# A change to a kernel

A Trainium2 kernel in raw Bass. Each change is traced through the code before it is run; then its result is given, and at the end why.

## The inputs

From the reference program:

~~~python
kernel_name = 'mk_seq_postln_d2_jaxref_r8_927d2f'
~~~

The reference program's inputs, by name, type and shape:

~~~text
L0_attn_x: float32 [4, 512, 256]
L0_attn_wq: float32 [256, 2048]
L0_attn_w_down: float32 [256, 128]
L0_attn_w_up: float32 [128, 4096]
L0_attn_wo: float32 [2048, 256]
L0_ffn_W_router: float32 [256, 8]
L0_ffn_W_gate: float32 [256, 688]
L0_ffn_W_up: float32 [256, 688]
L0_ffn_W_down: float32 [688, 256]
L0_ffn_sA_gate: float32 [256, 8]
L0_ffn_sB_gate: float32 [8, 688]
L0_ffn_sA_up: float32 [256, 8]
L0_ffn_sB_up: float32 [8, 688]
L0_ffn_sA_down: float32 [688, 8]
L0_ffn_sB_down: float32 [8, 256]
L0_ffn_A_gate: float32 [8, 256, 8]
L0_ffn_B_gate: float32 [8, 8, 688]
L0_ffn_A_up: float32 [8, 256, 8]
L0_ffn_B_up: float32 [8, 8, 688]
L0_ffn_A_down: float32 [8, 688, 8]
L0_ffn_B_down: float32 [8, 8, 256]
L0_ffn_expert_bias: float32 [8]
L1_attn_Wq: float32 [256, 2048]
L1_attn_Wk: float32 [256, 2048]
L1_attn_Wv: float32 [256, 2048]
L1_attn_Wo: float32 [2048, 256]
L1_attn_bo: float32 [256]
L1_ffn_gate_w: float32 [64, 256]
L1_ffn_w_gate: float32 [64, 256, 176]
L1_ffn_w_up: float32 [64, 256, 176]
L1_ffn_w_down: float32 [64, 176, 256]
L1_ffn_sw_gate: float32 [256, 352]
L1_ffn_sw_up: float32 [256, 352]
L1_ffn_sw_down: float32 [352, 256]
~~~

## The kernel

This version passes the check below. Parts that the changes do not touch are left out, as marked.

~~~python
from contextlib import ExitStack
import numpy as np
import concourse.bass as bass
from concourse import mybir
ALU = mybir.AluOpType
ACT = mybir.ActivationFunctionType
AX_X = mybir.AxisListType.X
F32 = mybir.dt.float32
F32R = mybir.dt.float32r
BF16 = mybir.dt.bfloat16
U32 = mybir.dt.uint32
P = 128
BATCH, T, D = 4, 512, 256
# ... lines 14 to 19 left out
STEPS = 2 * BATCH
EPS = 1e-5
F0, E0, R0 = 688, 8, 8
NL = (1 + E0) * R0
NA = E0 + 2 * NL
NX, NB = 80, 104
FT0 = 6
F0S = [(i * 128, 128) for i in range(4)] + [(512, 112), (624, 64)]
M0 = 128
LB = 2 * F0 + F0S[-1][1]
# ... lines 30 to 45 left out
def program(nc, io, out):
    ctx = ExitStack()
    with ctx:
# ... lines 49 to 55 left out
        def place(name, kb, shape, dt=F32):
            with ExitStack() as stack:
                if kb:
                    stack.enter_context(nc.sbuf_tensor(name + "_below", [P, int(kb * 256)], F32))
                return stack.enter_context(nc.sbuf_tensor(name, shape, dt))
# ... lines 61 to 64 left out
        ebias = place("ebias", 17.5, [P, E0])
# ... lines 66 to 91 left out
        probs = [place(f"probs{i}", 154 + 5 * i, [P, 10 * P]) for i in range(2)]
        pT = place("pT", 164, [P, TPB - 1, T], F32R)
        pT_low = place("pT_low", 191, [P, TPB - 1, T], F32R)
        pT_end = place("pT_end", 207, [P, P])
# ... lines 96 to 102 stand in the diff
        dn_high = [place(f"dn_high{j}", at, [M0, FT0 // 2, D + NL], F32R) for j, at in enumerate((198.6875, 150))]
        ldn = place("ldn", 140, [NL, D])
        gu = [place(f"gu{h}", 20 + 11 * h, [P, KD, 2 * F0], F32R) for h in range(2)]
        lb_wide = place("lb_wide", 42, [P, LB], F32R)
        lb_rest = place("lb_rest", 47.625, [NB, LB], F32R)
        la = [place(f"la{h}", 53.25 + 1.25 * h, [P, KD, NA], F32R) for h in range(2)]
        x1T = [[place(f"x1T{i}{h}", at + 4 * h, [P, KD, T], F32R) for h in range(2)] for i, at in enumerate((60, 102))]
        xaT_wide = place("xaT_wide", 68, [P, 2, T], F32R)
        xaT_rest = place("xaT_rest", 56, [NB, 2, T], F32R)
# ... lines 112 to 114 left out
        hid_high = [place(f"hid_high{j}", at, [M0, 2, T], F32R) for j, at in enumerate((170, 186, 154))]
        haT = place("haT", 88, [NL, T])
        xa = place("xa", 90, [P, TPB, 2 * NX])
        ha = place("ha", 92.5, [P, TPB, NL])
# ... lines 119 to 123 left out
        sig = place("sig", 99, [P, TPB, E0])
        biased = place("biased", 99.25, [P, TPB, E0])
# ... lines 126 to 128 left out
        one0 = place("one0", 100.25, [P, TPB, E0])
        one1 = place("one1", 100.5, [P, TPB, E0])
        picked = place("picked", 100.75, [P, TPB, E0])
        den = place("den", 101, [P, TPB])
        wexp = place("wexp", 101.25, [P, TPB, 1 + E0])
        wnext = place("wnext", 101.5, [P, TPB, 1 + E0])
        x2 = [place(f"x2{h}", 158 + 16 * h, [P, TILES, D], F32R) for h in range(2)]
        CH = 4 * P
# ... lines 137 to 145 left out
        wk3_later = [place(f"wk3_later{h}", at, [P, CHUNKS - 1, KD, CH], F32R) for h, at in enumerate((190, 98))]
        x2T = [[place(f"x2T{b}{h}", at + 4 * h, [P, KD, T], F32R) for h in range(2)] for b, at in enumerate((60, 20, 28, 36))]
# ... lines 148 to 162 left out
        x3T = [[place(f"x3T{i}{h}", a, [P, KD, T], F32R) for h, a in enumerate(at)]
               for i, at in enumerate(((100, 117), (109, 113), (32, 36), (48, 52)))]
        rows = [place(f"rows{i}", at, [P, TPB, ROW]) for i, at in enumerate((61, 56, 104, 40))]
# ... lines 166 to 185 left out
        same = place("same", 40, [P, GROUPS, P], F32R)
# ... lines 187 to 189 left out
        onehot = [place(f"onehot{h}", at, [P, TOK], F32R) for h, at in enumerate((32, 76))]
# ... lines 191 to 211 left out
        eg = [place(f"eg{i}", at, [P, 4, 2, 2, I1]) for i, at in enumerate(EXPERTS_AT)]
        ed = [place(f"ed{i}", at + 11, [IH, 4, 2, D]) for i, at in enumerate(EXPERTS_AT)]
# ... lines 214 to 217 left out
        ones = place("ones", 19, [P, 1])
        x_in = [sem(f"x_in{b}") for b in range(BATCH)]
        wd_loaded, wvo_loaded = sem("wd_loaded"), sem("wvo_loaded")
        wq_loaded, wk_loaded = sem("wq_loaded"), sem("wk_loaded")
        zeroed, consts_ready = sem("zeroed"), sem("consts_ready")
# ... lines 223 to 229 stand in the diff
        wv_turned, wvT_ready, u_ready, u_copied = sem("wv_turned"), sem("wvT_ready"), sem("u_ready"), sem("u_copied")
        wq_hi, wq_lo, wk_hi, wk_lo = sem("wq_hi"), sem("wq_lo"), sem("wk_hi"), sem("wk_lo")
        proj_ready, products_ready, roped = sem("proj_ready"), sem("products_ready"), sem("roped")
        scores_ready, negmax_ready, probs_ready = sem("scores_ready"), sem("negmax_ready"), sem("probs_ready")
# ... lines 234 to 271 left out
        ksb_ready, kv_ready, kvhi_ready, kvlo_ready = (
            sem("ksb_ready"), sem("kv_ready"), sem("kvhi_ready"), sem("kvlo_ready"))
        qk_ready, norm_ready, kvo_ready = sem("qk_ready"), sem("norm_ready"), sem("kvo_ready")
        qt_ready, qnhi_ready, qnlo_ready, kvohi_ready, kvolo_ready = (
            sem("qt_ready"), sem("qnhi_ready"), sem("qnlo_ready"), sem("kvohi_ready"), sem("kvolo_ready"))
# ... lines 277 to 283 stand in the diff
        var_ready, rstd_ready = sem("var_ready"), sem("rstd_ready")
        x1_ready, x1_turned, x1hi_ready, x1lo_ready = sem("x1_ready"), sem("x1_turned"), sem("x1hi_ready"), sem("x1lo_ready")
        logits_ready, sig_ready, xa_ready, xa_turned = sem("logits_ready"), sem("sig_ready"), sem("xa_ready"), sem("xa_turned")
        xahi_ready, xalo_ready = sem("xahi_ready"), sem("xalo_ready")
        gate_ready, gated_ready, hid_ready = sem("gate_ready"), sem("gated_ready"), sem("hid_ready")
        down_ready, ha_ready, ha_turned, haT_ready, ffn_ready = (
            sem("down_ready"), sem("ha_ready"), sem("ha_turned"), sem("haT_ready"), sem("ffn_ready"))
        ffn_added = sem("ffn_added")
        wo3_hi, wo3_hi_first = chi_ready, BATCH
# ... lines 293 to 298 stand in the diff
        x_dram = io["L0_attn_x"].rearrange("b (i p) d -> b p i d", p=P)
        out_dram = out.rearrange("b (i p) d -> b p i d", p=P)
        wq_dram = io["L0_attn_wq"].rearrange("(k p) n -> p k n", p=P)
        wup_dram = io["L0_attn_w_up"].rearrange("p (h w d) -> p h w d", w=2, d=DH)
        wo_dram = io["L0_attn_wo"].rearrange("(h p) n -> p h n", p=DH)
# ... lines 304 to 313 left out
        down_dram = io["L1_ffn_w_down"].rearrange("x (p k) n -> p x (k n)", k=2)
        def wait_rows(engine, b):
            engine.wait_ge(rows_stored[b], rows_stored_first[b] + (48 if b == 0 else 32))
        def wait_gathered(engine, quarters):
            for q in quarters:
# ... lines 319 to 325 stand in the diff
            return 6 if b else 0
        def xa_bank(b):
            return 4 if b else 5
        OUT_TILES = (2, 3, 0, 1)
# ... lines 330 to 333 left out
        def _(sp):
# ... lines 335 to 343 left out
            sp.dma_start(rope[:], io["rope"].rearrange("w p t -> p w t")).then_inc(rope_loaded, 16)
# ... lines 345 to 348 left out
            sp.wait_ge(out_ready, 2 * STEPS * (PAIRS - 2))
            f, size = F0S[-1]
            gate_dram, up_dram = (io["L0_ffn_W_" + name].rearrange("(k p) n -> p k n", p=P) for name in ("gate", "up"))
            sp.dma_start(gu_in[:, :, 0:F0], gate_dram).then_inc(gu_loaded, 16)
# ... lines 353 to 366 stand in the diff
                    sp.dma_start(la_in[:, :, at:at + R0], io["L0_ffn_sA_" + name].rearrange("(k p) n -> p k n", p=P)).then_inc(la_loaded, 16)
# ... lines 368 to 373 stand in the diff
                             io["L0_ffn_W_down"][inner, :].rearrange("(i p) n -> p i n", p=size)).then_inc(dn_loaded, 16)
                sp.dma_start(dn[0:size, lo:hi, D:D + R0],
                             io["L0_ffn_sA_down"][inner, :].rearrange("(i p) n -> p i n", p=size)).then_inc(dn_loaded, 16)
                for i in range(lo, hi):
                    sp.dma_start(dn[0:size, i, D + R0:D + NL].rearrange("p (e r) -> p e r", r=R0),
                                 io["L0_ffn_A_down"][:, F0S[i][0]:F0S[i][0] + size, :].rearrange("e p r -> p e r")).then_inc(dn_loaded, 16)
            sp.dma_start(ebias[:], io["L0_ffn_expert_bias"].rearrange("(a e) -> a e", a=1).broadcast_to([P, E0])).then_inc(la_loaded, 16)
            w3 = {n: io["L1_attn_W" + n].rearrange("(k p) n -> p k n", p=P) for n in "qkv"}
            wo3_dram = io["L1_attn_Wo"].rearrange("(j p) n -> p j n", p=P)
            sp.wait_ge(roped, 4 * STEPS * PAIRS)
            load_small()
            sp.dma_start(bo_sb[:], io["L1_attn_bo"].rearrange("(a e) -> a e", a=1).broadcast_to([P, D])).then_inc(dn_loaded, 16)
            sp.wait_ge(acc_added, 4 * STEPS * PAIRS)
            sp.dma_start(ldn[0:R0, :], io["L0_ffn_sB_down"]).then_inc(dn_loaded, 16)
            sp.dma_start(ldn[R0:NL, :], io["L0_ffn_B_down"].rearrange("e r n -> (e r) n")).then_inc(dn_loaded, 16)
            def load_chunk(c):
                cols = bass.ds(c * CH, CH)
                wait_past(sp, wq3_ready, PPC * c)
                sp.dma_start(wq3_in[:], w3["q"][:, :, cols]).then_inc(wq3_loaded, 16)
                wait_past(sp, wv3_ready, c)
                sp.dma_start(wv3_in[:], w3["v"][:, :, cols]).then_inc(wv3_loaded, 16)
                sp.dma_start(wv_end[:], io["L1_attn_Wv"][D - 1:D, cols].broadcast_to([P, CH])).then_inc(wv3_loaded, 16)
# ... lines 396 to 398 left out
                sp.dma_start(wk3_in[:], w3["k"][:, :, cols]).then_inc(wk3_loaded, 16)
            def load_key_sums(n, half):
# ... lines 401 to 403 left out
                sp.dma_start(ksb[half][:], ks_dram[half:half + 1, :].broadcast_to([P, CH])).then_inc(ksb_ready, 16)
# ... lines 405 to 417 left out
            for w, name in enumerate(("gate", "up")):
                sp.dma_start(sw_in[:, :, w, :], io["L1_ffn_sw_" + name].rearrange("(k p) n -> p k n", p=P)).then_inc(sw_loaded, 16)
            sp.dma_start(gw_in[:], io["L1_ffn_gate_w"]).then_inc(sw_loaded, 16)
            sp.dma_start(swd[:, 0, :], io["L1_ffn_sw_down"][0:118, :]).then_inc(sw_loaded, 16)
            sp.dma_start(swd[0:117, 1:3, :], io["L1_ffn_sw_down"][118:352, :].rearrange("(i p) n -> p i n", p=117)).then_inc(sw_loaded, 16)
            load_key_sums(BLOCKS - 1, (BATCH - 1) % 2)
            def load_hidden(s):
                i = s % RING
                for w, name in enumerate(("gate", "up")):
                    sp.dma_start(eg[i][:, :, w, :, :].rearrange("p x k n -> p x (k n)"),
                                 io["L1_ffn_w_" + name].rearrange("x (p k) n -> p x (k n)", k=2)[:, 4 * s:4 * s + 4, :]).then_inc(e_loaded[i], 16)
            def load_down(s):
                i = s % RING
                for lo, hi in ((0, 80), (80, IH)):
                    sp.dma_start(ed[i][lo:hi].rearrange("p x k n -> p x (k n)"),
                                 down_dram[lo:hi, 4 * s:4 * s + 4, :]).then_inc(e_loaded[i], 16)
# ... lines 434 to 461 left out
            for lo in (0, TPB // 2):
                hi = lo + TPB // 2
                sp.wait_ge(last_done, last_done_first + hi)
                sp.dma_start(out_dram[BATCH - 1][:, lo:hi, :], fin[:, (BATCH - 1) * TPB + lo:(BATCH - 1) * TPB + hi, :]).then_inc(stored, 16)
            sp.wait_ge(stored, 16 * (BATCH + 1))
        @block.gpsimd
        def _(pool):
            nc.gpsimd.memset(ident[:], 0.0).then_inc(zeroed, 1)
            nc.gpsimd.memset(causal[:], 0.0).then_inc(zeroed, 1)
            nc.gpsimd.memset(ones[:], 1.0).then_inc(consts_ready, 1)
# ... lines 472 to 479 left out
            def rotate(dst, b, idx, parity, scores_before):
# ... lines 481 to 484 left out
                for h in range(2):
                    r = slice(64 * h, 64 * h + 64)
                    nc.gpsimd.tensor_tensor(dst[0:64, h, b, :], byc[r, 0, :], bys[r, 1, :],
                                            ALU.subtract).then_inc(roped, 1)
# ... lines 489 to 493 left out
            def weights_rest(o, whole, hi, turned, ready, count, signal):
                pool.wait_ge(roped, 4 * turned)
                pool.wait_ge(ready, count)
                nc.gpsimd.tensor_tensor(o, whole, hi.bitcast(F32), ALU.subtract).then_inc(signal, 1)
                pool.wait_ge(signal, count)
            def u_rest(j, turned):
                pool.wait_ge(roped, 4 * turned)
                pool.wait_ge(uhi_ready, uhi_first + j + 1)
                nc.gpsimd.tensor_tensor(U_low[:, 2 * j:2 * j + 2, :], U[:, 2 * j:2 * j + 2, :],
                                        U_high[:, 2 * j:2 * j + 2, :].bitcast(F32), ALU.subtract).then_inc(ulo_ready, 1)
# ... lines 504 to 508 left out
            def pair(g, first, last):
                for n in range(STEPS - LOOK if last else STEPS):
                    b = (n + LOOK) // 2 % BATCH
                    if n == 3 and not last:
                        weights_rest(wq[1][:], wq_in[:], wq[0][:], g * STEPS + LOOK + n, wq_hi, g + 2, wq_lo)
                    if n == 4 and not last:
                        weights_rest(wk[1][:], wk_in[:], wk[0][:], g * STEPS + LOOK + n, wk_hi, g + 2, wk_lo)
                    before = g * (4 * STEPS) + 4 * (2 * (n // 2) - 2)
                    if first and n < STEPS - LOOK:
                        before = None
                    rotate((qT, kT)[n % 2], b, g * STEPS + (LOOK + n), n % 2, before)
# ... lines 520 to 526 left out
            def x2_rest(b):
                pool.wait_ge(x2hi_ready, b + 1)
                t = slice(b * TPB, b * TPB + TPB)
                nc.gpsimd.memset(x2[0][:, t, D - 1:D].bitcast(F32), 1.0).then_inc(x2_ones, 1)
                nc.gpsimd.memset(x2[1][:, t, D - 1:D].bitcast(F32), 0.0).then_inc(x2_ones, 1)
# ... lines 532 to 539 stand in the diff
                if m == 1:
# ... lines 541 to 560 stand in the diff
            pool.wait_ge(acc_added, 4 * STEPS * PAIRS)
            pool3_done = [0, 0]
            def halve(whole, hi, lo, ready, between=None):
                one = ones[0:whole.shape[0], :]
                if len(whole.shape) == 3:
                    one = one.rearrange("p (a n) -> p a n", a=1)
                nc.gpsimd.tensor_tensor(hi, whole, one.broadcast_to(list(whole.shape)), ALU.mult).then_inc(pool3, 1)
# ... lines 568 to 571 left out
                nc.gpsimd.tensor_tensor(lo, whole, hi.bitcast(F32), ALU.subtract).then_inc(ready, 1)
            def halve_wq3(p):
                j = slice(p * P, (p + 1) * P)
# ... lines 575 to 584 left out
            def centre_wv3(c):
                pool.wait_ge(wv3_loaded, 32 * c + 32)
                nc.gpsimd.tensor_tensor(wv3[:], wv3_in[:], wv_end[:].rearrange("p (a n) -> p a n", a=1).broadcast_to([P, KD, CH]),
                                        ALU.subtract).then_inc(wv3_ready, 1)
# ... lines 589 to 614 left out
            def root16(b, n):
                at = slice(b * TPB, b * TPB + TPB)
                pool.wait_ge(var_ready, n)
                nc.gpsimd.tensor_tensor(rstd16[:, at], vareps16[:, at], halfp[:], ALU.pow).then_inc(rstd_ready, 1)
            def chunk3(c, first, last):
                for b in range(BATCH):
                    n = c * BATCH + b
                    for i in range(TPB):
# ... lines 623 to 628 left out
                        nc.gpsimd.tensor_tensor(qk[:], q3[:], ksb[b % 2][:], ALU.mult).then_inc(qk_ready, 1)
# ... lines 630 to 689 left out
        def _(act):
            def copy(o, i):
                return nc.scalar.activation(o, i, ACT.Copy)
# ... lines 693 to 708 left out
            nc.scalar.dma_start(wd_in[:], io["L0_attn_w_down"].rearrange("(k p) n -> p k n", p=P)).then_inc(wd_loaded, 16)
# ... lines 710 to 713 left out
            copy(wd[0][:], wd_in[:]).then_inc(wd_hi, 1)
# ... lines 715 to 726 left out
            for j in range(4):
                act.wait_ge(wv_turned, j + 1)
                copy(wvT[:, 4 * j:4 * j + 4, :], ps[:, (0, 1, 4, 5)[j], :].rearrange("p (i l) -> p i l", i=4)).then_inc(wvT_ready, 1)
# ... lines 730 to 737 left out
            def step(g, n, first, last):
                s = g * STEPS + n
# ... lines 740 to 747 left out
                                         bias=nm[:, hh, i:i + 1], scale=-1.0,
                                         accum_out=rs[:, hh, i:i + 1]).then_inc(probs_ready, 1)
                exps(0)
                exps(1)
# ... lines 752 to 757 stand in the diff
                    act.wait_ge(proj_ready, s + LOOK)
                    split_wq(g + 1)
                if n == 4 and not last:
                    act.wait_ge(proj_ready, s + LOOK)
# ... lines 762 to 781 left out
            def pair(g, first, last):
                for n in range(STEPS):
# ... lines 784 to 788 left out
            def scores0(b):
                act.wait_ge(logits_ready, b + 1)
                if b == 0:
                    act.wait_ge(w0_lo, w0_first + 3)
                bank = logits_bank(b)
                nc.scalar.activation(sig[:].rearrange("p (k i) e -> p k i e", k=2),
                                     ps[:, bank:bank + 2, 0:2 * NA].rearrange("p k (i c) -> p k i c", i=2)[:, :, :, 0:E0],
                                     ACT.Sigmoid).then_inc(sig_ready, 1)
            def xa_halves(b):
                for w in range(2):
                    act.wait_ge(xa_turned, b * 2 + (w + 1))
                    copy(xaT_wide[0:64, w, :], ps[0:64, xa_bank(b) + w, :])
                    copy(xaT_rest[0:NX, w, :], ps[0:NX, xa_bank(b) + w, :]).then_inc(xahi_ready, 1)
# ... lines 802 to 809 left out
            def dn_halves(j):
                act.wait_ge(dn_loaded, 15 * 16)
                if j:
                    act.wait_ge(acc_added, 4 * STEPS * PAIRS)
                if j == 0:
                    copy(dn_high[0][:], dn[:, 0:3, :]).then_inc(dn_hi, 1)
                else:
                    copy(dn_high[1][:, 0:1, :], dn[:, 3:4, :])
                    copy(dn_high[1][0:112, 1:2, :], dn[0:112, 4:5, :])
                    copy(dn_high[1][0:64, 2:3, :], dn[0:64, 5:6, :]).then_inc(dn_hi, 1)
            def ffn0(b, last):
                for m, (f, size) in enumerate(F0S):
# ... lines 822 to 839 left out
                act.wait_ge(ha_turned, b + 1)
                copy(haT[:], ps[0:NL, 6, :]).then_inc(haT_ready, 1)
                if not last:
                    xa_halves(b + 1)
# ... lines 844 to 853 stand in the diff
            def relu(o, i):
                return nc.scalar.activation(o, i, ACT.Relu)
            def keys(n, p, bank=1):
                act.wait_ge(k_ready, 4 * n + (p + 1))
# ... lines 858 to 879 left out
            def chunk3(c, first, last):
                for b in range(BATCH):
                    n = c * BATCH + b
                    for i in range(TPB):
# ... lines 884 to 893 left out
                        if i == 0:
# ... lines 895 to 897 left out
                            for h in range(2):
                                r = slice(64 * h, 64 * h + 64)
# ... lines 900 to 989 left out
            def gate(s):
# ... lines 991 to 993 left out
            def outputs4(s):
                act.wait_ge(y_ready, s + 1)
                if s + RING < GROUPS:
                    i = s % RING
                    for lo, hi in ((0, 80), (80, IH)):
                        nc.scalar.dma_start(ed[i][lo:hi].rearrange("p x k n -> p x (k n)"),
                                            down_dram[lo:hi, 4 * (s + RING):4 * (s + RING) + 4, :]).then_inc(e_loaded[i], 16)
# ... lines 1001 to 1006 left out
            gate(0)
            for s in range(GROUPS):
# ... lines 1009 to 1012 left out
                if s + 1 < GROUPS:
                    gate(s + 1)
# ... lines 1015 to 1031 left out
        def _(dve):
            def rest(o, whole, hi):
                return nc.vector.tensor_tensor(o, whole, hi.bitcast(F32), ALU.subtract)
# ... lines 1035 to 1043 left out
            def products(idx, parity, early, between=None):
# ... lines 1045 to 1047 left out
                for w in range(2):
                    if w and between is not None:
                        o_rest(between)
                    nc.vector.tensor_tensor(prod[parity][w][:], ps[:, BA:BA + 2, :],
                                            rope[:, w:w + 1, :].broadcast_to([P, 2, T]), ALU.mult).then_inc(products_ready, 1)
# ... lines 1053 to 1061 left out
            dve.wait_ge(wd_hi, 1)
            rest(wd[1][:], wd_in[:], wd[0][:]).then_inc(wd_lo, 1)
# ... lines 1064 to 1090 left out
            def statistics(tiles, n):
                nc.vector.memset(scratch[:], 0.0)
                for i, a in enumerate(tiles):
# ... lines 1094 to 1107 left out
            def step(g, n, first, last):
                s = g * STEPS + n
                hh = n % 2
                following = not (last and n == STEPS - 1)
                if n <= STEPS - LOOK or not last:
# ... lines 1113 to 1117 left out
                if not (first and n == 0):
                    add(s - 1, (n - 1) % STEPS)
# ... lines 1120 to 1124 left out
                for i in (2, 3):
                    dve.wait_ge(pt_copied, 4 * s + 2 * i - 2)
                    q = slice(i * P, (i + 1) * P)
# ... lines 1128 to 1130 left out
                if last:
# ... lines 1132 to 1134 left out
                    if n == 5:
                        dve.wait_ge(rstd_ready, 1)
                        nc.vector.scalar_tensor_tensor(out=shift1[:], in0=meanvar[:, :, 0], scalar=-1.0, in1=rstd[:],
                                                       op0=ALU.mult, op1=ALU.mult).then_inc(shift_ready, 1)
# ... lines 1139 to 1144 left out
            def add(s, n):
                b, hh = n // 2, n % 2
                dve.wait_ge(rinv_ready, s + 1)
                for j, i in enumerate(OUT_TILES):
# ... lines 1149 to 1152 left out
                    nc.vector.scalar_tensor_tensor(out=a, in0=ps[:, out_bank(i), (i % 2) * D:(i % 2 + 1) * D],
                                                   scalar=rinv[:, hh, i:i + 1], in1=a,
                                                   op0=ALU.mult, op1=ALU.add).then_inc(acc_added, 1)
            def pair(g, first, last):
                for n in range(STEPS):
# ... lines 1158 to 1164 left out
            def norm1(b, part):
                if part == 0:
                    statistics(tiles(b), None)
                if part == 1:
                    dve.wait_ge(rstd_ready, 2 * b)
                    dve.wait_ge(x1_turned, 2 * b)
                    for i, a in enumerate(tiles(b)):
                        nc.vector.tensor_scalar(x1s[:, i, :], a, meanvar[:, i, 0:1], rstd[:, i:i + 1],
                                                ALU.subtract, ALU.mult).then_inc(x1_ready, 1)
                if part == 2:
                    for i, a in enumerate(tiles(b)):
                        link(nc.vector.tensor_scalar(a, a, meanvar[:, i, 0:1], rstd[:, i:i + 1], ALU.subtract, ALU.mult))
            def route0(b):
                bank = logits_bank(b)
                dve.wait_ge(sig_ready, b + 1)
                link(nc.vector.tensor_tensor(biased[:], sig[:], ebias[:].rearrange("p (a e) -> p a e", a=1).broadcast_to([P, TPB, E0]),
# ... lines 1181 to 1190 left out
                for n, o in enumerate((one0, one1)):
                    link(nc.vector.tensor_tensor(o[:], iota8[:, 0:E0].rearrange("p (a e) -> p a e", a=1).broadcast_to([P, TPB, E0]),
                                                 topf[:, :, n:n + 1].broadcast_to([P, TPB, E0]), ALU.is_equal))
# ... lines 1194 to 1196 left out
                link(nc.vector.tensor_tensor(picked[:], one0[:], sig[:], ALU.mult))
# ... lines 1198 to 1200 left out
                link(nc.vector.tensor_scalar(den[:], den[:], 1e-8, float(R0), ALU.add, ALU.mult))
# ... lines 1202 to 1204 left out
                link(nc.vector.tensor_tensor(wnext[:, :, 1:1 + E0], picked[:],
                                             den[:].rearrange("p (i a) -> p i a", a=1).broadcast_to([P, TPB, E0]), ALU.mult))
                settle()
                for k in range(2):
                    nc.vector.tensor_tensor(
                        xa[:, 2 * k:2 * k + 2, :].rearrange("p i (w c) -> p i w c", w=2)[:, :, :, NL:NX],
                        ps[:, bank + k, 0:2 * NA].rearrange("p (i c) -> p i c", i=2)[:, :, E0:NA].rearrange(
                            "p i (w c) -> p i w c", w=2)[:, :, :, NL - R0:NL],
                        wnext[:, 2 * k:2 * k + 2, E0:E0 + 1].rearrange("p i (a e) -> p i a e", a=1).broadcast_to([P, 2, 2, R0]),
                        ALU.mult)
                for i in range(TPB):
                    w = wnext[:, i:i + 1, :].rearrange("p a (e r) -> p a e r", r=1).broadcast_to([P, 2, 1 + E0, R0])
                    nc.vector.tensor_tensor(
                        xa[:, i, :].rearrange("p (w c) -> p w c", w=2)[:, :, 0:NL].rearrange("p w (e r) -> p w e r", r=R0),
                        ps[:, bank + i // 2, (i % 2) * NA + E0:(i % 2 + 1) * NA].rearrange("p (w e r) -> p w e r", w=2, r=R0),
                        w, ALU.mult).then_inc(xa_ready, 1)
            def take_weights():
                link(nc.vector.tensor_scalar(wexp[:], wnext[:], 1.0, None, ALU.mult))
            def xa_rests(b):
                for w in range(2):
                    dve.wait_ge(xahi_ready, b * 2 + (w + 1))
                    rest(xaT_wide[64:P, w, :], ps[0:64, xa_bank(b) + w, :], xaT_rest[0:64, w, :])
                    rest(xaT_rest[96:NB, w, :], ps[64:NL, xa_bank(b) + w, :], xaT_rest[64:NL, w, :]).then_inc(xalo_ready, 1)
# ... lines 1228 to 1231 left out
            def norm2(b):
                for i, a in enumerate(tiles(b)):
                    nc.vector.tensor_scalar(a, a, meanvar[:, i, 0:1], rstd[:, i:i + 1],
                                            ALU.subtract, ALU.mult).then_inc(x2_ready, 1)
            def add_bias(b):
                dve.wait_ge(x2lo_ready, b + 1)
                r = acc[:, b * TPB:(b + 1) * TPB, :]
                return nc.vector.tensor_tensor(r, r, bo_sb[:].rearrange("p (a n) -> p a n", a=1).broadcast_to([P, TPB, D]), ALU.add)
            def hid_rest(b, m):
                size = F0S[m][1]
# ... lines 1242 to 1248 stand in the diff
                    rest(dn_low[:, 3:4, :], dn[:, 3:4, :], dn_high[1][:, 0:1, :])
                    rest(dn_low[0:112, 4:5, :], dn[0:112, 4:5, :], dn_high[1][0:112, 1:2, :])
                    rest(dn_low[0:64, 5:6, :], dn[0:64, 5:6, :], dn_high[1][0:64, 2:3, :]).then_inc(dn_lo, 1)
            def ffn0(b, last):
                for m, (f, size) in enumerate(F0S):
# ... lines 1254 to 1256 left out
                    if m < FT0 - 1:
                        nc.vector.tensor_tensor(hidT[0:size, m, :], gated[m % 2][0:size, :], ps[0:size, 2 + m % 2, :],
                                                ALU.mult).then_inc(hid_ready, 1)
                    else:
                        nc.vector.tensor_tensor(hidT[0:size, m, :], gated[m % 2][64:64 + size, :], ps[64:64 + size, m % 2, :],
                                                ALU.mult).then_inc(hid_ready, 1)
# ... lines 1263 to 1281 left out
                for i in range(TPB):
# ... lines 1283 to 1285 left out
                    dve.wait_ge(down_ready, b * TPB + (i + 1))
                    nc.vector.tensor_tensor(ha[:, i, :].rearrange("p (e r) -> p e r", r=R0),
                                            ps[:, i, D:D + NL].rearrange("p (e r) -> p e r", r=R0),
                                            wexp[:, i, :].rearrange("p (e r) -> p e r", r=1).broadcast_to([P, 1 + E0, R0]),
                                            ALU.mult).then_inc(ha_ready, 1)
# ... lines 1291 to 1302 stand in the diff
            link(nc.vector.memset(wnext[:], 1.0 / R0))
            dve.wait_ge(w0_lo, w0_first + 4)
            route0(0)
            take_weights()
            o_rest(STEPS * PAIRS - 1)
            xa_rests(0)
            add(STEPS * PAIRS - 1, STEPS - 1)
            dve.wait_ge(acc_added, 4 * STEPS * PAIRS)
            for b in range(BATCH):
                ffn0(b, b == BATCH - 1)
            def relu_rest(o, whole, hi):
                return nc.vector.scalar_tensor_tensor(out=o, in0=whole, scalar=0.0, in1=hi.bitcast(F32),
                                                      op0=ALU.max, op1=ALU.subtract)
# ... lines 1316 to 1325 left out
            def statistics16(b, source, between=None):
# ... lines 1327 to 1334 left out
                at = slice(b * TPB, b * TPB + TPB)
                nc.vector.tensor_scalar(vareps16[:, at], meanvar16[:, at, 1], EPS, None, ALU.add).then_inc(var_ready, 1)
            def rows4(b):
                dve.wait_ge(rstd_ready, b + 9)
                for i in range(TPB):
                    t = b * TPB + i
                    nc.vector.tensor_scalar(rows[b][:, i, 0:D], acc[:, t, :], meanvar16[:, t, 0:1], rstd16[:, t:t + 1],
                                            ALU.subtract, ALU.mult).then_inc(x3_ready, 1)
# ... lines 1343 to 1350 left out
            def chunk3(c, first, last):
                for b in range(BATCH):
                    n = c * BATCH + b
                    for i in range(TPB):
# ... lines 1355 to 1367 left out
                        if i == 0:
                            dve.wait_ge(kvhi_ready, 2 * n + 2)
                            for h in range(2):
                                r = slice(64 * h, 64 * h + 64)
                                rest(kvT[1][r, :, r], ps[r, 2, :].rearrange("p (j e) -> p j e", j=PPC)[:, :, r],
                                     kvT[0][r, :, r]).then_inc(kvlo_ready, 1)
                        if i == 1:
                            for k in range(2):
                                dve.wait_ge(kvohi_ready, 2 * n + (k + 1))
                                at = slice(2 * k, 2 * k + 2)
                                rest(kvo[1][:, at, :], ps[:, 3 + 2 * k, :].rearrange("p (j n) -> p j n", j=2),
                                     kvo[0][:, at, :]).then_inc(kvolo_ready, 1)
# ... lines 1380 to 1392 left out
                        nc.vector.tensor_tensor(qs[:].rearrange("p (h e) -> p h e", e=64), q3[:].rearrange("p (h e) -> p h e", e=64),
                                                nrm[:].rearrange("p (h a) -> p h a", a=1).broadcast_to([P, CH // 64, 64]),
                                                ALU.mult).then_inc(qs_ready, 1)
# ... lines 1396 to 1428 left out
            def hidden4(b, m):
# ... lines 1430 to 1433 left out
                nc.vector.tensor_tensor(hid4[0:size, m, :], gate_buffer(b, m)[0:size, :], ps[0:size, gate_banks(b, m)[1], :],
                                        ALU.mult).then_inc(hid4_ready, 1)
            def bcast(ap, shape):
                return ap.broadcast_to(shape)
            def first_tokens(o, whole, other):
                for r in range(KEPT):
                    settle()
                    ins = nc.vector.max(o[:, 8 * r:8 * r + 8], whole)
                    if r < KEPT - 1:
                        link(ins)
                        settle()
                        link(nc.vector.match_replace(other, o[:, 8 * r:8 * r + 8], whole, 0.0))
                        whole, other = other, whole
                return ins
            def list_tokens(b):
                dve.wait_ge(marked_turned, b + 1)
                dve.wait_ge(consts4, 2)
                link(nc.vector.scalar_tensor_tensor(out=cand[0][:], in0=ps[:, 3, 0:2 * P], scalar=0.0, in1=countdown[:, b, :],
                                                    op0=ALU.is_lt, op1=ALU.mult))
# ... lines 1453 to 1459 left out
            def choose(b):
# ... lines 1461 to 1466 left out
                nc.vector.tensor_tensor(rows[b][:, :, D:ROW], e4[:], bcast(sm4[:].rearrange("p (i a) -> p i a", a=1), [P, TPB, E1]),
                                        ALU.mult).then_inc(scored, 1)
# ... lines 1469 to 1471 left out
            def take_slots():
                dve.wait_ge(slots_turned, 1)
                nc.vector.tensor_scalar(idxf[:], ps[:, 3, 2 * P:2 * P + GROUPS], -1.0, float(TOK), ALU.mult, ALU.add).then_inc(idx_ready, 1)
# ... lines 1475 to 1502 left out
            def match_slots(q):
                dve.wait_ge(idx_turned, q + 1)
                at = slice(4 * q, 4 * q + 4)
                nc.vector.tensor_tensor(same[:, at, :], ps[:, q % 2, :].rearrange("p (s n) -> p s n", s=4),
                                        bcast(idxf[:, at].rearrange("p (s a) -> p s a", a=1), [P, 4, P]), ALU.is_equal).then_inc(same_ready, 1)
# ... lines 1508 to 1510 left out
            def find_repeats(h):
                at = slice(2 * h, 2 * h + 2)
# ... lines 1513 to 1516 left out
                link(nc.vector.tensor_tensor(masked[:], same[:, at, :], bcast(tri[:].rearrange("p (a n) -> p a n", a=1), [P, 2, P]), ALU.mult))
                settle()
                link(nc.vector.tensor_reduce(again[:, at], masked[:], AX_X, ALU.max))
            def scatter_rows():
# ... lines 1521 to 1523 left out
                for o in range(2):
                    link(nc.vector.tensor_scalar(spare[:, o:GROUPS:2], idxf[:, o:GROUPS:2], -1.0, lane[:, o:o + 1], ALU.mult, ALU.add))
                settle()
                link(nc.vector.tensor_tensor(spare[:], spare[:], again[:], ALU.mult))
# ... lines 1528 to 1537 left out
            def hidden_rows(s):
                dve.wait_ge(actE_ready, s + 1)
                wait_past(dve, hE_turned, s)
                nc.vector.tensor_tensor(hE[:], actE[:], ps[:, 1, I1:2 * I1], ALU.mult).then_inc(hE_ready, 1)
            def rest_of_outputs(s):
                dve.wait_ge(y_scaled, s + 1)
                nc.vector.scalar_tensor_tensor(out=y_rest[s % 2][:], in0=ps[:, 3, 0:D], scalar=wslot[:, s:s + 1], in1=y_in[s % 2][:],
                                               op0=ALU.mult, op1=ALU.subtract).then_inc(y_rest_ready, 1)
# ... lines 1546 to 1602 left out
            def last_shift(b):
                dve.wait_ge(rstd_ready, 13 + b)
                at = slice(b * TPB, b * TPB + TPB)
                nc.vector.scalar_tensor_tensor(out=shift16[:, at], in0=meanvar16[:, at, 0], scalar=-1.0, in1=rstd16[:, at],
                                               op0=ALU.mult, op1=ALU.mult).then_inc(shift_ready, 1)
            def last_tiles():
                b = BATCH - 1
                dve.wait_ge(rstd_ready, 13 + b)
                for t in range(b * TPB, b * TPB + TPB):
                    nc.vector.tensor_scalar(fin[:, t, :], fin[:, t, :], meanvar16[:, t, 0:1], rstd16[:, t:t + 1],
                                            ALU.subtract, ALU.mult).then_inc(last_done, 1)
# ... lines 1614 to 1621 left out
        def _(pe):
# ... lines 1623 to 1645 left out
            pe.wait_ge(wd_lo, 1)
# ... lines 1647 to 1673 left out
            def turn_wv():
                pe.wait_ge(wvo_loaded, 32)
                for j in range(4):
# ... lines 1677 to 1681 left out
                    last.then_inc(wv_turned, 1)
            def multiply_wv_wo(j):
                pe.wait_ge(wvT_ready, max(j // 2 + 1, (1, 1, 1, 2, 3, 4, 1, 1)[j]))
# ... lines 1685 to 1736 left out
            def step(g, n, first, last_pair):
                s = g * STEPS + n
                b, hh = n // 2, n % 2
                before = (s - 1, g if n else g - 1, (n - 1) % STEPS)
# ... lines 1741 to 1746 left out
                pe.wait_ge(roped, g * (4 * STEPS) + 4 * (2 * b + 2))
# ... lines 1748 to 1757 left out
                if n + LOOK < STEPS or not last_pair:
                    project((n + LOOK) % 2, (n + LOOK) // 2 % BATCH, s + LOOK, g if n + LOOK < STEPS else g + 1)
# ... lines 1760 to 1762 left out
                for i in range(TPB):
# ... lines 1764 to 1772 left out
                    for k in range(i + 1):
                        at = k if i != 1 else k + 1
                        off = P * (i * (i + 1) // 2 + k)
                        last = pe.transpose(ps[:, bank, at * P:(at + 1) * P], probs[hh][:, off:off + P], ident[:])
                    if i:
                        last.then_inc(transposed, 1)
            def pair(g, first, last):
                for n in range(STEPS):
# ... lines 1781 to 1794 left out
            def turn_xa(b, which=(0, 1)):
                pe.wait_ge(xa_ready, b * TPB + TPB)
                pe.wait_ge(x1lo_ready, b * KD + KD)
                for w in which:
                    for i in range(TPB):
                        last = pe.transpose(ps[0:NX, xa_bank(b) + w, i * P:(i + 1) * P], xa[:, i, w * NX:(w + 1) * NX], ident[:])
# ... lines 1801 to 1808 left out
            def base_products(b, m, w):
                f, size = F0S[m]
# ... lines 1811 to 1814 left out
                at = f + w * (F0 + F0S[-1][1])
                for k in range(KD):
                    mm3(ps[0:size, 2 * w + m % 2, :], lambda a: gu[a][:, k, at:at + size],
                        lambda c: x1T[b % 2][c][:, k, :], k == 0, False)
            def ffn0(b, first, last_one):
                def base(m, w):
                    base_products(b, m, w)
                def lora(m, w):
                    f, size = F0S[m]
                    at, wide, bank = f + w * (F0 + 2 * F0S[-1][1]), size, 2 * w + m % 2
                    if m == FT0 - 1:
                        at, wide, bank = f + w * size, 2 * size, m % 2
                    pe.matmul(ps[0:wide, bank, :], lb_wide[:, at:at + wide], xaT_wide[:, w, :], start=False, stop=False)
                    last = pe.matmul(ps[0:wide, bank, :], lb_rest[:, at:at + wide], xaT_rest[:, w, :], start=False,
# ... lines 1829 to 1837 left out
                if first:
                    project_out(STEPS * PAIRS - 1, PAIRS - 1, STEPS - 1)
# ... lines 1840 to 1856 left out
                if first:
                    pe.wait_ge(dn_loaded, 15 * 16)
                    pe.wait_ge(dn_lo, dn_first + 2)
                pe.wait_ge(hidhi_ready, hidhi_first + b * FT0 + FT0)
                for i in range(TPB):
# ... lines 1862 to 1864 left out
                    t = slice(i * P, (i + 1) * P)
                    for m, (f, size) in enumerate(F0S):
                        rows_in = hid_high[m // 2][0:size, m % 2, t]
                        pe.matmul(ps[:, i, 0:D + NL], rows_in, dn_high[m // 3][0:size, m % 3, :], start=m == 0, stop=False)
                        pe.matmul(ps[:, i, 0:D + NL], rows_in, dn_low[0:size, m, :], start=False, stop=False)
                    if i == 0:
                        pe.wait_ge(hidlo_ready, hidlo_first + b * FT0 + FT0)
                    for m, (f, size) in enumerate(F0S):
                        last = pe.matmul(ps[:, i, 0:D + NL], hid_low[0:size, m, t], dn_high[m // 3][0:size, m % 3, :],
                                         start=False, stop=m == FT0 - 1)
                    last.then_inc(down_ready, 1)
                for i in range(TPB):
# ... lines 1877 to 1879 left out
                    last = pe.transpose(ps[0:NL, 6, i * P:(i + 1) * P], ha[:, i, :], ident[:])
# ... lines 1881 to 1887 left out
            pe.wait_ge(w0_lo, w0_first + 3)
            first_products(0)
            pv_and(STEPS * PAIRS - 1, STEPS - 1)
            pe.wait_ge(w0_lo, w0_first + 3)
# ... lines 1892 to 1898 stand in the diff
                if not (isinstance(u, int) and u == 0):
                    pe.wait_ge(q_copied, u)
                t = slice(i * P, i * P + P)
                for k in range(KD):
                    last = mm3(ps[:, 0, :], lambda a: x2T[b][a][:, k, t], lambda h: wq3[h][:, k, :], k == 0, k == KD - 1)
                last.then_inc(q_ready, 1)
            def keys(n, c, b, p, bank=1):
                if not (isinstance(n, int) and n == 0):
                    pe.wait_ge(klo_ready, 4 * n + p)
                t = slice(p * P, p * P + P)
# ... lines 1909 to 1926 left out
            def key_values(n):
                pe.wait_ge(g_copied, 2 * n + 2)
                for p in range(PPC):
                    for k in (1, 0):
                        for h in range(2):
                            j = slice(p * P + 64 * h, p * P + 64 * h + 64)
# ... lines 1933 to 2065 left out
            def down4_products(b, h):
                if h == 0:
                    pe.wait_ge(hid4_ready, b * FT1 + FT1)
                for j in range(2):
                    i = 2 * h + j
                    for m, (f, size) in enumerate(F1T):
# ... lines 2072 to 2098 left out
            def turn_indices(q):
# ... lines 2100 to 2103 left out
                for s in range(4):
                    last = pe.transpose(ps[:, q % 2, s * P:(s + 1) * P],
                                        idxf[:, 4 * q + s:4 * q + s + 1].broadcast_to([P, P]), ident[:])
# ... lines 2107 to 2117 left out
            def gate_up(s):
                pe.wait_ge(xsT_ready, s + 1)
                pe.wait_ge(e_loaded[s % RING], e_loaded_first[s % RING] + 64 * (s // RING) + 64)
# ... lines 2121 to 2228 left out
def kernel(**inputs):
# ... lines 2230 to 2232 left out
    arrays, io = {}, {}
    for name in _INS + ["rope"]:
        a = rope_tables() if name == "rope" else np.ascontiguousarray(inputs[name])
        arrays[f"in_{name}_dram"] = a
        io[name] = nc.dram_tensor(f"in_{name}_dram", a.shape, mybir.dt.from_np(a.dtype), kind="ExternalInput").ap()
# ... lines 2238 to 2240 left out
~~~

## The check

Each version is built for the chip and then run in the instruction-level simulator with its race detector on. The run must end, and the outputs must be finite and agree with the reference within bounds. A version can fail by a data race, a semaphore race, a deadlock, NaN or inf, wrong values, a read of memory that it has not written, or a refusal by the build. The simulator fills memory that was never written with NaN and refuses most reads of bytes that still belong to an earlier tile. The race detector takes semaphore waits and drains, with what follows from them, as order. Queue order serves between TensorE's matmuls and transposes, except in the row-tile case below; on another engine it does not order a compute instruction's write after an earlier compute instruction's read, whatever the distance. It also counts as data races, when nothing orders them, two engines on one PSUM bank and 32-partition quadrant, reads included; two matmuls from different row tiles of one tiling mode into one bank and quadrant; and two Pool instructions in which different Q7 cores both read or both write the same 16 partitions, the cores being counted from each operand's start partition. A wait on an engine's compute instruction covers its earlier compute instructions. Most reads of SBUF or PSUM bytes last written under another tensor's name are refused, padding included.

## Change 1, to the kernel above

~~~diff
--- before.py
+++ after.py
@@ -96,7 +96,7 @@
         oT_high = place("oT_high", 172, [P, T], F32R)
         oT_low = place("oT_low", 197, [P, T], F32R)
         gu_in = place("gu_in", 89, [P, KD, 2 * F0])
-        lb_in = place("lb_in", 137, [NB, LB])
+        lb_in = place("lb_in", 137, [NX, LB])
         dn = place("dn", 174, [M0, FT0, D + NL])
         la_in = place("la_in", 143, [P, KD, NA])
         dn_low = place("dn_low", 191, [M0, FT0, D + NL], F32R)
@@ -223,7 +223,7 @@
         x_turned, xhi_ready, xlo_ready = sem("x_turned"), sem("xhi_ready"), sem("xlo_ready")
         wd_hi, wd_lo = sem("wd_hi"), sem("wd_lo")
         w0_hi, w0_lo, w0_first = wd_hi, wd_lo, 1
-        dn_hi, dn_lo, dn_first = wd_hi, wd_lo, 8
+        dn_hi, dn_lo, dn_first = wd_hi, wd_lo, 7
         olo_ready, olo_first = x_turned, KD * BATCH
         c_ready, chi_ready, clo_ready, ctok_ready = sem("c_ready"), sem("chi_ready"), sem("clo_ready"), sem("ctok_ready")
         c_turned, rope_loaded = sem("c_turned"), sem("rope_loaded")
@@ -277,7 +277,7 @@
         out3_ready, added3 = sem("out3_ready"), sem("added3")
         gu_loaded, lb_loaded, la_loaded, dn_loaded = sem("gu_loaded"), sem("lb_loaded"), sem("la_loaded"), sem("dn_loaded")
         e_loaded = x_in + [gu_loaded, lb_loaded]
-        e_loaded_first = (16, 16, 16, 16, 48, 288)
+        e_loaded_first = (16, 16, 16, 16, 48, 144)
         rows_stored = [sem("rows_stored"), rope_loaded, la_loaded, dn_loaded]
         rows_stored_first = (0, 16, 16 * 8, 16 * 15)
         dchain = sem("dchain")
@@ -293,6 +293,8 @@
         wq3_hi, wq3_hi_first = xhi_ready, KD * BATCH
         hidhi_ready, hidhi_first = pt_copied, 4 * STEPS * PAIRS
         hidlo_ready, hidlo_first = ptlo_ready, 3 * STEPS * PAIRS
+        rows_zeroed, rows_zeroed_first = wv_turned, 4
+        lb_copied, lb_copied_first = wvT_ready, 4
         x2_ready, x2hi_ready, x2lo_ready = sem("x2_ready"), sem("x2hi_ready"), sem("x2lo_ready")
         LOOK = 4
         PROJECTIONS = STEPS * PAIRS
@@ -319,7 +321,7 @@
                 engine.wait_ge(gathered[q], 16 * (GROUPS // 4))
         w0_pieces = [([h[:, k, F0 * w:F0 * w + F0] for h in gu], gu_in[:, k, F0 * w:F0 * w + F0]) for w in (1, 0) for k in range(KD)]
         w0_pieces.insert(2, ([h[:] for h in la], la_in[:]))
-        w0_pieces.append(([lb_wide[0:64], lb_rest[0:64]], lb_in[0:64]))
+        w0_pieces.append(([lb_wide[0:NX], lb_rest[0:NL]], lb_in[:]))
         def x1_bank(b):
             return 4 if b else BA
         def logits_bank(b):
@@ -353,14 +355,6 @@
             sp.dma_start(gu_in[:, :, F0:F0 + size], up_dram[:, :, f:F0]).then_inc(gu_loaded, 16)
             sp.dma_start(gu_in[:, :, F0 + size:2 * F0], up_dram[:, :, 0:f]).then_inc(gu_loaded, 16)
             def load_small():
-                for w, name in enumerate(("gate", "up")):
-                    for to, lo, hi in ((0, 0, F0),) if w == 0 else ((F0 + size, f, F0), (F0 + 2 * size, 0, f)):
-                        cols = slice(to, to + hi - lo)
-                        sp.dma_start(lb_in[0:R0, cols], io["L0_ffn_sB_" + name][:, lo:hi]).then_inc(lb_loaded, 16)
-                        sp.dma_start(lb_in[R0:NL, cols],
-                                     io["L0_ffn_B_" + name][:, :, lo:hi].rearrange("e r n -> (e r) n")).then_inc(lb_loaded, 16)
-                        for at in range(NL, NB, R0):
-                            sp.dma_start(lb_in[at:at + R0, cols], io["L0_ffn_B_" + name][E0 - 1][:, lo:hi]).then_inc(lb_loaded, 16)
                 sp.dma_start(la_in[:, :, 0:E0], io["L0_ffn_W_router"].rearrange("(k p) n -> p k n", p=P)).then_inc(la_loaded, 16)
                 for w, name in enumerate(("gate", "up")):
                     at = E0 + w * NL
@@ -368,6 +362,13 @@
                     for k in range(KD):
                         sp.dma_start(la_in[:, k, at + R0:at + NL].rearrange("p (e r) -> p e r", r=R0),
                                      io["L0_ffn_A_" + name].rearrange("e (k p) r -> k p e r", p=P)[k]).then_inc(la_loaded, 16)
+                for w, name in enumerate(("gate", "up")):
+                    for to, lo, hi in ((0, 0, F0),) if w == 0 else ((F0 + size, f, F0), (F0 + 2 * size, 0, f)):
+                        cols = slice(to, to + hi - lo)
+                        sp.dma_start(lb_in[0:R0, cols], io["L0_ffn_sB_" + name][:, lo:hi]).then_inc(lb_loaded, 16)
+                        sp.dma_start(lb_in[R0:NL, cols],
+                                     io["L0_ffn_B_" + name][:, :, lo:hi].rearrange("e r n -> (e r) n")).then_inc(lb_loaded, 16)
+                        sp.dma_start(lb_in[NL:NX, cols], io["L0_ffn_B_" + name][E0 - 1][:, lo:hi]).then_inc(lb_loaded, 16)
             for lo, hi, size in ((0, 4, 128), (4, 5, 112), (5, 6, 64)):
                 inner = slice(F0S[lo][0], F0S[hi - 1][0] + size)
                 sp.dma_start(dn[0:size, lo:hi, 0:D],
@@ -532,8 +533,12 @@
                 nc.gpsimd.tensor_tensor(x2[1][:, t, 0:D - 1], acc[:, t, 0:D - 1], x2[0][:, t, 0:D - 1].bitcast(F32),
                                         ALU.subtract).then_inc(x2lo_ready, 1)
             pool.wait_ge(roped, 4 * PROJECTIONS)
+            nc.gpsimd.memset(lb_rest[64:96].bitcast(F32), 0.0).then_inc(rows_zeroed, 1)
+            nc.gpsimd.memset(xaT_rest[64:96].bitcast(F32), 0.0).then_inc(rows_zeroed, 1)
+            pool.wait_ge(rows_zeroed, rows_zeroed_first + 2)
+            nc.gpsimd.memset(lb_in[:, F0:F0 + F0S[-1][1]], 0.0).then_inc(rows_zeroed, 1)
+            pool.wait_ge(rows_zeroed, rows_zeroed_first + 3)
             pool.wait_ge(gu_loaded, 48)
-            nc.gpsimd.memset(lb_in[:, F0:F0 + F0S[-1][1]], 0.0).then_inc(w0_hi, 1)
             for m, (halves, whole) in enumerate(w0_pieces):
                 if m == 2:
                     pool.wait_ge(la_loaded, 8 * 16)
@@ -541,20 +546,17 @@
                     root(1)
                     pool.wait_ge(rstd_ready, 1)
                 if m == 5:
-                    pool.wait_ge(lb_loaded, 288)
+                    pool.wait_ge(lb_loaded, 144)
                 one = ones[0:whole.shape[0], :]
                 if len(whole.shape) == 3:
                     one = one.rearrange("p (a n) -> p a n", a=1)
                 nc.gpsimd.tensor_tensor(halves[0], whole, one.broadcast_to(list(whole.shape)), ALU.mult).then_inc(w0_hi, 1)
-                pool.wait_ge(w0_hi, w0_first + 1 + m + 1)
+                pool.wait_ge(w0_hi, w0_first + m + 1)
+                if m == 5:
+                    pool.wait_ge(lb_copied, lb_copied_first + 1)
+                    whole, halves[0] = lb_in[0:NL], lb_wide[0:NL]
                 nc.gpsimd.tensor_tensor(halves[1], whole, halves[0].bitcast(F32), ALU.subtract).then_inc(w0_lo, 1)
-            one = ones[64:NB, :].broadcast_to([NB - 64, LB])
-            nc.gpsimd.tensor_tensor(lb_rest[64:NB], lb_in[64:NB], one, ALU.mult).then_inc(w0_hi, 1)
-            nc.gpsimd.memset(xaT_rest[64:96].bitcast(F32), 0.0)
-            pool.wait_ge(w0_hi, w0_first + 1 + 7)
             pool.wait_ge(w0_lo, w0_first + 6)
-            nc.gpsimd.tensor_tensor(lb_rest[64:NL], lb_in[64:NL], lb_rest[64:NL].bitcast(F32), ALU.subtract).then_inc(w0_lo, 1)
-            pool.wait_ge(w0_lo, w0_first + 7)
             root(2)
             root(3)
             x2_rest(0)
@@ -752,6 +754,10 @@
                 if not start:
                     act.wait_ge(pv_done, s)
                     copy(oT_high[:], ps[:, BO, :]).then_inc(ot_copied, 1)
+                if last and n == STEPS - 1:
+                    act.wait_ge(rows_zeroed, rows_zeroed_first + 3)
+                    act.wait_ge(lb_loaded, 144)
+                    copy(lb_rest[64:NX], lb_in[64:NX]).then_inc(lb_copied, 1)
                 exps(2)
                 exps(3)
                 if n == 3 and not last:
@@ -844,10 +850,11 @@
                 if not last:
                     x2_rows(b)
             scores0(0)
+            act.wait_ge(w0_lo, w0_first + 6)
+            copy(lb_wide[64:P], lb_in[0:64])
+            copy(lb_rest[96:NB], lb_in[64:NL])
             act.wait_ge(pv_done, STEPS * PAIRS)
             copy(oT_high[:], ps[:, BO, :]).then_inc(ot_copied, 1)
-            act.wait_ge(w0_lo, w0_first + 7)
-            copy(lb_wide[64:P], lb_in[0:64])
             xa_halves(0)
             for b in range(BATCH):
                 ffn0(b, b == BATCH - 1)
@@ -1242,7 +1249,7 @@
                 dve.wait_ge(hidhi_ready, hidhi_first + b * FT0 + (m + 1))
                 rest(hid_low[0:size, m, :], hidT[0:size, m, :], hid_high[m // 2][0:size, m % 2, :]).then_inc(hidlo_ready, 1)
             def dn_rest(j):
-                dve.wait_ge(dn_hi, dn_first + 1 + j + 1)
+                dve.wait_ge(dn_hi, dn_first + j + 1)
                 if j == 0:
                     rest(dn_low[:, 0:3, :], dn[:, 0:3, :], dn_high[0][:]).then_inc(dn_lo, 1)
                 else:
@@ -1291,12 +1298,12 @@
                 if not last:
                     dve.wait_ge(ha_ready, b * TPB + TPB)
                     take_weights()
-                    xa_rests(b + 1)
                 for i, a in enumerate(tiles(b)):
                     dve.wait_ge(ffn_ready, b * TPB + (i + 1))
                     nc.vector.tensor_tensor(a, a, ps[:, i:i + 1, 0:D], ALU.add).then_inc(ffn_added, 1)
                 dve.wait_ge(ffn_added, b * TPB + TPB)
                 if not last:
+                    xa_rests(b + 1)
                     statistics(tiles(b), 2 * b + 3)
                     norm2(b)
             dve.wait_ge(la_loaded, 8 * 16)
@@ -1892,7 +1899,7 @@
             base_products(0, 0, 1)
             base_products(0, 1, 1)
             turn_xa(0)
-            pe.wait_ge(w0_lo, w0_first + 7)
+            pe.wait_ge(w0_lo, w0_first + 6)
             for b in range(BATCH):
                 ffn0(b, b == 0, b == BATCH - 1)
             def queries(u, b, i):
~~~

### Trace

1. Hunks in order.
- `lb_in` shrinks from `[NB, LB]` to `[NX, LB]`, that is from 104 to 80 rows.
- `dn_first` goes from 8 to 7.
- The last entry of `e_loaded_first` goes from 288 to 144.
- New aliases: `rows_zeroed` on `wv_turned` from 4, `lb_copied` on `wvT_ready` from 4.
- The last piece of `w0_pieces` becomes `lb_wide[0:80]`, `lb_rest[0:72]`, whole `lb_in`.
- SP loads `la_in` before `lb_in`, with one copy of the last expert's rows.
- Pool zeroes `lb_rest[64:96]`, `xaT_rest[64:96]` and a column strip of `lb_in` first; its tail block goes.
- ACT copies `lb_rest[64:80]` in the last step, and `lb_wide[64:128]` and `lb_rest[96:104]` after `scores0(0)`.
- `dn_rest` drops a +1. `xa_rests(b + 1)` moves after the adds. PE waits for `w0_first + 6`.

2. Load counts. There are three column groups: 0:688, 752:816 and 816:1440. Each has three DMAs, so nine in all, and 9 × 16 = 144. This matches both waits and `e_loaded_first`. The strip 688:752 is only memset, and no DMA touches it. The `la_loaded` count is 1 + 2 × (1 + 2) + 1 (ebias) = 8, unchanged by the reordering.

3. `w0_hi` and `w0_lo`. There are six pieces: four gu, la at index 2, lb last. `wd_hi` and `wd_lo` stand at 1. The wait `w0_first + m + 1` asks for 2 at m = 0, 4 at m = 2 and 7 at m = 5, the sum of 1 and the m + 1 increments so far. `w0_lo` also ends at 7. So `dn_first = 7` is right: the `dn_hi` increments reach 8 and 9, and `dn_rest` waits for 7 + j + 1. PE's `dn_first + 2` is 9. Could an ACT `dn_hi` increment stand in for a Pool one? `dn_high[0]` starts at 198.6875 KiB, inside `oT_low` (197 to 199), so it cannot be written before the last output projection. That is after ACT's wait for `w0_lo` at 7, though the call line of `dn_halves` is left out.

4. Are the contraction rows still the same sum?
- `lb_wide[0:64]` holds high rows against `xaT_wide[0:64]` high; `lb_wide[64:128]` holds high rows 0:64 against the low rests.
- `lb_rest[0:72]` holds the low part against high `xaT_rest[0:72]`.
- Rows 72:80 hold the high part of the last expert. The DMA fills `lb_in[NL:NX]` with `B[E0 - 1]`, and xa columns `NL:NX` repeat that expert's columns. This supplies high × high for rows 64:72.
- Rows 80:96 are zero on both sides. Rows 96:104 hold high `lb_in[64:72]` against `xaT_rest[96:NB]`, the low rests.

All three products are present once each. The low part is `lb_in[0:NL]` minus `lb_wide[0:NL]`, read while `lb_wide[64:72]` still holds rows 64:72.

5. Who writes each row of `lb_rest` before PE reads 104 rows? Pool's memset writes 64:96. ACT writes 64:80, Pool's subtraction writes 0:72, and ACT writes 96:104. The final owners are Pool for 0:72, ACT for 72:80, the memset for 80:96 and ACT for 96:104, with no gap. No bytes are read under another name.

6. Are those overlapping writes ordered? ACT runs `act.wait_ge(rows_zeroed, rows_zeroed_first + 3)` before its copy of 64:80. The third increment follows Pool's own wait for +2, so both earlier memsets are covered. It also waits for `lb_loaded` at 144. Pool then runs `pool.wait_ge(lb_copied, lb_copied_first + 1)` before it writes `lb_rest[0:72]`. ACT overwrites `lb_wide[64:P]` only after `w0_lo` at `w0_first + 6`, which is the completion of the subtraction that read `lb_wide[64:72]`. These four semaphores close the chain.

7. Pool against Pool. The Trainium skill's GPSIMD page says consecutive Pool instructions are no barrier between Q7 cores, and the check counts cores from the start partition. The two memsets at partition 64 use the same numbering. `lb_in[:]` starts at 0 and is preceded by the wait for +2; the pieces, also starting at 0, are preceded by the wait for +3. `rotate` with its split starts is covered by the wait for all of `roped`. No mixed pair is left unordered.

8. Do the borrowed semaphores mix? `wv_turned` gets four early PE increments, and ACT waits for 1 to 4 ahead of its steps. Pool adds 5 to 7 after all `roped`. `wvT_ready` gets four ACT increments, and PE's printed waits on it are at most 4. The fifth comes from ACT's last step. Other aliases on either would stand in left-out lines and are not guessed at.

9. Can ACT's new waits lock? ACT in step n = 7 waits for Pool's memsets, which need only the last `roped`, and for SP's loads, which need the same. Projections run four steps ahead (`LOOK = 4`), so the last are issued by step 3. Pool then stalls at m = 5 for ACT, but DVE's step 5 needs only `rstd_ready` 1, from `root(1)` at m = 1. The printed later waits for `w0_lo` at 3 or 4 need m ≤ 3. ACT's wait for 6 after `scores0(0)`, ahead of the `oT_high` copy, needs Pool's m = 5, already released by step 7. No cycle appears.

10. Earlier memsets and old tenants. `lb_in`'s strip is now written before `gu_loaded`, but after all `roped`, the same event that lets SP's DMAs write that buffer. `lb_rest` and `xaT_rest` are now written before `root(1)`; what lived at 47.6 to 60 KiB is left out. Operands of the projections would be dead by then, since `roped` follows `products_ready` and `proj_ready`. This stays a residual doubt.

11. Does PE see ACT's unsignalled copies of `lb_wide[64:P]` and `lb_rest[96:NB]`? They precede `xa_halves(0)` on ACT, whose `xahi_ready` increments cover earlier ACT work. DVE waits on these and then signals `xalo_ready`. The wait ahead of `lora` is left out; its operands from `xa_rests` require such a wait. The same signal covers rows 80:96 of `xaT_rest`, since ACT waited for Pool.

12. The moved `xa_rests(b + 1)`. It reads banks 4 and 5 after `ffn_added` instead of before. `ffn_ready` for b needs `haT`, which does not depend on the rests for b + 1, so DVE does not wait on itself. `lora` of b + 1 still needs the rests. The printed PE writes in the gap go to banks 0 to 3 (`2 * w + m % 2`, `i`) and bank 6. A bank 4 or 5 write there would stand in left-out lines.

13. Operand legality. ACT's operands start at partitions 64, 96 and 0, with at most 64 partitions. Pool touches SBUF only. `halves` is a list, so `halves[0] = lb_wide[0:NL]` is a legal assignment.

14. Weighing. Counts, rows and ordering agree. The riskiest new access is Pool's write of `lb_rest[0:72]` over ACT's rows, closed by `pool.wait_ge(lb_copied, lb_copied_first + 1)`. The remaining doubt is the unseen former tenant under the early memsets, then PE writes beside the moved `xa_rests`. The forecast is a pass.

Verdict before the run: it passes the check (chance of passing: 80 in 100).

### Result

The version passed the check. It also gave the right result on a Trainium2 chip.

## Why change 1 passed

A near version failed with a data race:

~~~text
RaceCondition: Serialization hazard (Pool instruction with Q7 core 0 writing SBUF partitions 64-79 then Pool instruction with Q7 core 4 writing SBUF partitions 64-79): the earlier instruction is Pool instruction #292 and engine Pool is only synchronized with Pool instructions through #290 when the current instruction issues; two Q7 cores both reading, or both writing, the same 16 SBUF partitions at the same time can corrupt data and hang the Pool engine (seen on trn2 hardware). Make the Pool engine wait for the earlier instruction's completion before it issues the current one.
Earlier instruction:
[cut]
~~~

From that version to this one:

~~~diff
--- before.py
+++ after.py
@@ -536,4 +536,5 @@
             nc.gpsimd.memset(lb_rest[64:96].bitcast(F32), 0.0).then_inc(rows_zeroed, 1)
             nc.gpsimd.memset(xaT_rest[64:96].bitcast(F32), 0.0).then_inc(rows_zeroed, 1)
+            pool.wait_ge(rows_zeroed, rows_zeroed_first + 2)
             nc.gpsimd.memset(lb_in[:, F0:F0 + F0S[-1][1]], 0.0).then_inc(rows_zeroed, 1)
             pool.wait_ge(rows_zeroed, rows_zeroed_first + 3)
~~~

The place most easily broken is Pool's three memsets after `pool.wait_ge(roped, 4 * PROJECTIONS)`. The first two write `lb_rest[64:96]` and `xaT_rest[64:96]`. Counted from start partition 64, core 0 writes partitions 64-79 and core 1 writes 80-95. The third writes all 80 rows of `lb_in` from partition 0, so core 4 writes partitions 64-79.

The line that keeps this right is `pool.wait_ge(rows_zeroed, rows_zeroed_first + 2)`, a wait for 6 on the semaphore behind `wv_turned`. It covers both earlier memsets before the third issues.

The near version differs only by lacking that line. Its message fits: core 0 writing 64-79, then core 4 writing 64-79, with Pool synchronized only through #290 while the earlier instruction is #292. The printed part gives no operands. Likely #292 is one of the two memsets at partition 64 and the later instruction is the `lb_in` memset. The following wait for `rows_zeroed_first + 3` comes too late to separate them.

The deciding rule comes from the check and the message: two Q7 cores writing the same 16 partitions must be separated by a completion wait or an explicit drain. The GPSIMD page of the Trainium skill supports it: consecutive Pool instructions are no barrier between cores. The passing version was also right on the chip; the near version's behaviour there is not run.

The trace in hindsight. Step 7 decided it: it compared the starts 64 and 0 and named the wait for +2 that stands between them. The final ranking put a different line first, Pool's write of `lb_rest[0:72]` after `lb_copied`, though the near version broke at step 7's place.

The recounts agree: 9 × 16 = 144 for `lb_loaded`, 8 DMAs on `la_loaded`, and 7 for the end of `w0_lo`.

Steps 3, 8, 10, 11 and 12 rested partly on left-out lines: the `dn_halves` call, other aliases, former tenants, the wait ahead of `lora`, and PE writes to banks 4 and 5. The pass settles these for this program under the simulator.

To carry over. When a change puts Pool memsets that start at partition 64 next to a Pool write that starts at partition 0 and reaches those rows, count the Q7 cores from each start and look for a completion wait or an explicit drain between them.
